# A change to a kernel

A Trainium2 kernel in raw Bass. Each change is traced through the code before it is run; then its result is given, and at the end why.

## The inputs

From the reference program:

~~~python
kernel_name = 'mk_conv_attn_hybrid_d2_conv_nhwc256_r2_bd814d'
~~~

The reference program's inputs, by name, type and shape:

~~~text
x: float32 [4, 32, 32, 128]
L0_conv_Wq: float32 [128, 128]
L0_conv_Wk: float32 [128, 128]
L0_conv_Wv: float32 [128, 128]
L0_conv_w_lr: float32 [128]
L0_conv_w_forget: float32 [128]
L0_conv_w_eta: float32 [128]
L0_conv_w1_0: float32 [128, 256]
L0_conv_w2_0: float32 [256, 128]
L0_conv_w1_1: float32 [128, 256]
L0_conv_w2_1: float32 [256, 128]
L1_attn_Wt: float32 [128, 32]
L1_attn_Wx: float32 [128, 32]
L1_attn_bh: float32 [32]
L1_attn_Wa: float32 [32, 1]
L1_attn_ba: float32 [1]
L1_ffn_Wr: float32 [128, 8]
L1_ffn_br: float32 [8]
L1_ffn_ln_g: float32 [8, 128]
L1_ffn_ln_b: float32 [8, 128]
L1_ffn_W1: float32 [8, 128, 512]
L1_ffn_b1: float32 [8, 512]
L1_ffn_W2: float32 [8, 512, 128]
L1_ffn_b2: float32 [8, 128]
~~~

## The kernel

This version passes the check below. Parts that the changes do not touch are left out, as marked.

~~~python
from contextlib import ExitStack
import concourse.bass as bass
from concourse import mybir
F32 = mybir.dt.float32
BF16 = mybir.dt.bfloat16
ALU = mybir.AluOpType
ACT = mybir.ActivationFunctionType
AX = mybir.AxisListType
B, T, C, D = 4, 32, 32, 128
S = T * C
NT = B * S // 128
DE = 256
# ... lines 13 to 15 left out
E = 8
H = 512
# ... lines 18 to 20 left out
C_ID, C_MEAN, C_GRP, C_BAND, C_EDGE, C_RANK, C_SEL = 0, 128, 256, 384, 544, 800, 808
C_ALL = C_SEL + 512
PARAMS = ("21", "11", "10", "20")
def prepare(nc, st, sb, inp, consts):
    sem = lambda name: st.enter_context(nc.semaphore(name))
# ... lines 26 to 28 left out
    with ExitStack() as ctx:
# ... lines 30 to 35 left out
        mv = ctx.enter_context(nc.sbuf_tensor("mv", [128, B, 2], F32))
# ... lines 37 to 46 left out
        load_x, load_c, load_w, load_p = sem("load_x"), sem("load_c"), sem("load_w"), sem("load_p")
# ... lines 48 to 56 left out
        with nc.Block() as block:
            @block.sync
            def _(sp):
# ... lines 60 to 63 left out
                sp.dma_start(sb["x1"][:, :, :], inp["x"].rearrange("b t c d -> (b t c) d").rearrange("(n p) d -> p n d", p=128)).then_inc(sb["load_xb"], 16)
            @block.scalar
            def _(act):
                for a, k in ((0, "L0_conv_Wq"), (128, "L0_conv_Wk"), (256, "L0_conv_Wv")):
                    act.dma_start(wcat[:, a:a + 128], inp[k]).then_inc(load_w, 16)
                for i, k in enumerate(("L0_conv_w_lr", "L0_conv_w_forget", "L0_conv_w_eta")):
                    act.dma_start(wcat[:, 384 + i:385 + i], inp[k].rearrange("(d a) -> d a", a=1)).then_inc(load_w, 16)
# ... lines 71 to 75 left out
                for g in range(T // 4):
                    act.wait_ge(xt_done, g + 1)
                    nc.scalar.copy(xf[:, 4 * g:4 * g + 4, :, :].rearrange("p t b c -> p (t b c)"), ps[g % 4][:, :]).then_inc(xf_ready, 1)
# ... lines 79 to 83 left out
                def k_turned(g):
                    act.wait_ge(qk_turned, 2 * g + 2)
                    nc.scalar.copy(sb["kf"][:, 4 * g:4 * g + 4, :].rearrange("p t n -> p (t n)"), ps[6 + g % 2][:, :]).then_inc(qk_ready, 1)
                for t in range(T):
                    act.wait_ge(proj_done, t + 1)
                    nc.scalar.copy(proj[:, t, :], ps[t % 4][:, 0:NP]).then_inc(proj_ready, 1)
# ... lines 90 to 103 left out
            def _(pe):
                cst = sb["cst"]
                ident = cst[:, C_ID:C_ID + 128]
                pe.wait_ge(load_c, 16)
                pe.wait_ge(load_x, 64)
                for t in range(T):
                    if t % 4 == 0 and t >= 16:
                        pe.wait_ge(xf_ready, t // 4 - 3)
                    i = nc.tensor.transpose(ps[(t // 4) % 4][:, 128 * (t % 4):128 * (t % 4) + 128], xs[:, t, :], ident)
# ... lines 113 to 119 left out
                pe.wait_ge(load_w, 16 * 6)
# ... lines 121 to 131 left out
                for g in range(T // 4):
# ... lines 133 to 135 left out
                    for j in range(2):
                        if g >= 2:
                            pe.wait_ge(q_copied, g - 1)
                        for i in range(4):
                            t = 4 * g + i
                            src = proj[:, t, 0:128] if j == 0 else sb["ktok"][:, t, :]
                            m = nc.tensor.transpose(ps[4 + 2 * j + g % 2][:, 128 * i:128 * i + 128], src, ident)
# ... lines 143 to 148 left out
            def _(dve):
# ... lines 150 to 157 left out
                for b in range(B):
                    i = nc.vector.bn_aggr(mv[:, b, :], bst[:, b, :, :].rearrange("p h s -> p (h s)"))
                i.then_inc(gn_chain, 1)
                dve.wait_ge(gn_chain, 2)
                nc.vector.tensor_copy(me[:, :, 0], mv[:, :, 0])
                for b in range(B):
                    i = nc.vector.scalar_tensor_tensor(out=me[:, b, 1:2], in0=mv[:, b, 0:1], scalar=mv[:, b, 0:1],
                                                       in1=mv[:, b, 1:2], op0=ALU.mult, op1=ALU.add)
# ... lines 166 to 173 left out
                nc.vector.scalar_tensor_tensor(out=gvar[:, :], in0=gvar[:, :], scalar=1e-5, in1=ge[:, :, 1],
                                               op0=ALU.add, op1=ALU.add).then_inc(gn_chain, 1)
# ... lines 176 to 181 left out
                for b in range(B):
                    nc.vector.tensor_scalar(xg[:, :, b, :], xf[:, :, b, :], grs[:, b:b + 1], gneg[:, b:b + 1],
                                            ALU.mult, ALU.add).then_inc(xg_ready, 1)
                for c in range(NCK):
                    st_ = slice(CH * c, CH * c + CH)
                    dve.wait_ge(sq_ready, c + 1)
                    nc.vector.tensor_reduce(ss[:, st_, :], squares(c).rearrange("p t (j f) -> p t j f", j=2), AX.X, ALU.add).then_inc(nrm_chain, 1)
# ... lines 189 to 197 left out
                for b in range(B):
                    nc.vector.tensor_copy(sb["coef"][:, :, b], gates[:, b, 1, :])
                    nc.vector.tensor_scalar(sb["coef"][:, :, 4 + b], gates[:, b, 0, :], -1.0, 1.0, ALU.mult, ALU.add)
# ... lines 201 to 207 left out
def learn(nc, st, sb):
    sem = lambda name: st.enter_context(nc.semaphore(name))
    with ExitStack() as ctx:
        def buf(name, shape):
            return ctx.enter_context(nc.sbuf_tensor("l_" + name, shape, F32))
# ... lines 213 to 226 left out
        def bank(name, n=1):
            return ctx.enter_context(nc.psum_tensor("lp_" + name, [128, 512 * n], F32))
# ... lines 229 to 235 left out
        wt_done, wt_ready = sem("l_wt"), sem("l_wt_ready")
# ... lines 237 to 259 left out
        def rotated(engine, forward, backward):
            forward(-1, grads=False)
            with engine.Fori(0, T - 1) as t:
# ... lines 263 to 266 left out
        with nc.Block() as block:
            @block.gpsimd
            def _(pool):
# ... lines 270 to 274 left out
                def ahead(t, k, i):
                    pool.wait_ge(em_ready, t * 3 + i)
                    pool.wait_ge(q_ready, t * 3 + i)
                    nc.gpsimd.tensor_tensor(P[k][:, :, :], P[k][:, :, :], eM[k][:, :, :], ALU.add).then_inc(p_ready, 1)
                def forward(p, grads=True, steps=True):
                    if grads:
                        ahead(p, "11", 3)
                        pool.wait_ge(q21_ready, p + 1)
                        for h in range(2):
                            pool.wait_ge(mom_ready, p * 8 + 8 + G21 + h + 1)
                            nc.gpsimd.tensor_tensor(W["21"][:, half(h), :], Q21[:, half(h), :], M["21"][:, half(h), :], ALU.add).then_inc(w_ready["21"], 1)
# ... lines 286 to 303 left out
            def _(act):
# ... lines 305 to 316 left out
                def feature(t, n, dst, width):
                    act.wait_ge(turned, t * 6 + n)
                    nc.scalar.copy(dst[:, :], ps_t[:, 0:width]).then_inc(gf_ready, 1)
                def wt(t, n, k, h):
                    act.wait_ge(wt_done, t * 6 + n + h + 1)
                    nc.scalar.copy(flat(WT[k][:, half(h), :]), wt_bank(k, h)).then_inc(wt_ready, 1)
                def masked(dst, src, ready):
                    for b in range(B):
                        i = nc.scalar.copy(dst[rows(b), b, :], src[rows(b), :])
# ... lines 326 to 332 left out
                def forward(p, grads=True, steps=True):
# ... lines 334 to 340 left out
                    nc.scalar.copy(cf[:, :], step_of(t, "coef")).then_inc(cf_in, 1)
# ... lines 342 to 352 left out
                def backward(t):
# ... lines 354 to 368 left out
                    for b in range(B):
                        i = nc.scalar.copy(km[rows(b), b, :], sb["ktok"][rows(b), bass.ds(t, 1), :].rearrange("p a n -> p (a n)"))
# ... lines 371 to 373 left out
                    nc.scalar.copy(g0c[:, :], g[0][:, :]).then_inc(g0c_ready, 1)
# ... lines 375 to 378 left out
                for k, p in (("20", ps_a), ("21", ps_t)):
                    for b in range(B):
                        i = nc.scalar.copy(W[k][:, b, :], p[:, 0:256])
# ... lines 382 to 386 left out
            def _(dve):
                def momentum(t, k, n, b):
                    dve.wait_ge(grad_done, t * 8 + n + b // 2 + 1)
                    i = nc.vector.scalar_tensor_tensor(out=M[k][:, b, :], in0=M[k][:, b, :], scalar=cf[:, b:b + 1],
                                                       in1=grad_bank(n, b // 2)[:, 256 * (b % 2):256 * (b % 2) + 256],
                                                       op0=ALU.mult, op1=ALU.add)
                    if b % 2:
                        i.then_inc(mom_ready, 1)
                def update(t, k, n, i, h):
                    dve.wait_ge(p_ready, t * 3 + i)
                    dve.wait_ge(grad_done, t * 8 + n + h + 1)
                    nc.vector.tensor_tensor(flat(W[k][:, half(h), :]), flat(P[k][:, half(h), :]), grad_bank(n, h), ALU.add).then_inc(w_ready[k], 1)
                def momentum_after(t, k, n, h):
                    nc.vector.tensor_tensor(flat(M[k][:, half(h), :]), flat(eM[k][:, half(h), :]), grad_bank(n, h), ALU.add).then_inc(mom_ready, 1)
                def slope_in(t, l):
                    dve.wait_ge(pre_ready, t * 4 + 2 * l + 2)
                    nc.vector.scalar_tensor_tensor(out=u[l][:, :], in0=aq[l][:, :], scalar=1.0, in1=ca[l][:, :],
                                                   op0=ALU.add, op1=ALU.mult).then_inc(u_ready[l], 1)
                    nc.vector.scalar_tensor_tensor(out=dd[l][:, :], in0=aq[l][:, :], scalar=1.0 / 3.0, in1=ca[l][:, :],
                                                   op0=ALU.add, op1=ALU.mult).then_inc(u_ready[l], 1)
                def slope_out(t, l):
                    dve.wait_ge(tanh_ready[l], t * 2 + 2)
                    dve.wait_ge(u_ready[l], t * 2 + 2)
                    nc.vector.scalar_tensor_tensor(out=dd[l][:, :], in0=tq[l][:, :], scalar=-1.0, in1=dd[l][:, :],
                                                   op0=ALU.add, op1=ALU.mult).then_inc(slope_ready[l], 1)
                    dve.wait_ge(slope_ready[l], t * 2 + 1)
                    nc.vector.scalar_tensor_tensor(out=gp[l][:, :], in0=th[l][:, :], scalar=0.5, in1=dd[l][:, :],
                                                   op0=ALU.mult, op1=ALU.add).then_inc(slope_ready[l], 1)
                def slope_times(t, l, p, n):
                    dve.wait_ge(slope_ready[l], t * 2 + 2)
                    dve.wait_ge(mm_done, t * 7 + n)
                    nc.vector.scalar_tensor_tensor(out=da[l][:, :], in0=gp[l][:, :], scalar=0.5, in1=p[:, 0:256],
                                                   op0=ALU.add, op1=ALU.mult).then_inc(chain, 1)
                def forward(p, grads=True, steps=True):
# ... lines 421 to 431 left out
                    if steps:
                        dve.wait_ge(mm_done, t * 7 + H1)
                        nc.vector.tensor_tensor(h1[:, :], ps_h[:, 0:128], step_of(t, "ktok"), ALU.add).then_inc(chain, 1)
                    if grads:
                        update(p, "11", G11, 3, 1)
                    if steps:
                        dve.wait_ge(chain, t * 6 + K_H1)
                        dve.wait_ge(cf_in, t + 1)
                        nc.vector.scalar_tensor_tensor(out=hv[:, :], in0=h1[:, :], scalar=cf[:, 8:9], in1=step_of(t, "vs"),
                                                       op0=ALU.mult, op1=ALU.subtract).then_inc(chain, 1)
# ... lines 442 to 449 left out
                def backward(t):
# ... lines 451 to 453 left out
                    nc.vector.scalar_tensor_tensor(out=dp[:, :], in0=ps_h[:, 0:128], scalar=cf[:, 8:9], in1=hv[:, :],
                                                   op0=ALU.mult, op1=ALU.add).then_inc(chain, 1)
# ... lines 456 to 459 left out
                    nc.vector.tensor_tensor(dh1[:, :], ps_h[:, 0:128], dp[:, :], ALU.add).then_inc(chain, 1)
# ... lines 461 to 476 left out
            def _(pe):
                ident = sb["cst"][:, C_ID:C_ID + 128]
# ... lines 479 to 490 left out
                def turn(x, width):
                    for h in range(width // 128):
                        i = nc.tensor.transpose(ps_t[:, 128 * h:128 * h + 128], x[:, 128 * h:128 * h + 128], ident)
                    i.then_inc(turned, 1)
                def turn_w(k, h):
                    for j in range(4):
                        i = nc.tensor.transpose(wt_bank(k, h)[:, 128 * j:128 * j + 128],
                                                W[k][:, 2 * h + j // 2, 128 * (j % 2):128 * (j % 2) + 128], ident)
                    i.then_inc(wt_done, 1)
# ... lines 500 to 504 left out
                def forward(p, grads=True, steps=True):
# ... lines 506 to 532 left out
                    if steps:
                        pe.wait_ge(wt_ready, t * 6 + X20 + 2)
# ... lines 535 to 549 left out
                def backward(t):
# ... lines 551 to 554 left out
                    pe.wait_ge(wt_ready, t * 6 + X21 + 2)
# ... lines 556 to 566 left out
                    pe.wait_ge(wt_ready, t * 6 + X11 + 2)
# ... lines 568 to 577 left out
                for k, p in (("20", ps_a), ("21", ps_t)):
                    for h in range(2):
                        i = nc.tensor.transpose(p[:, 128 * h:128 * h + 128], sb["first" + k][:, 128 * h:128 * h + 128], ident)
# ... lines 581 to 583 left out
def read_out(nc, st, sb, inp):
    sem = lambda name: st.enter_context(nc.semaphore(name))
    with ExitStack() as ctx:
        def buf(name, shape):
            return ctx.enter_context(nc.sbuf_tensor("r_" + name, shape, F32))
# ... lines 589 to 592 left out
        bst = buf("bst", [128, NT, 6])
        ps_a0, ps_a1 = (ctx.enter_context(nc.psum_tensor("rp_a" + n, [128, 1024], F32)) for n in "01")
        ps_h, ps_z, ps_x = (ctx.enter_context(nc.psum_tensor("rp_" + n, [128, 512], F32)) for n in "hzx")
# ... lines 596 to 604 left out
            return sb["qf"][:, n // 2, 16 * (n % 2):16 * (n % 2) + 16, :].rearrange("p t c -> p (t c)")
        with nc.Block() as block:
            @block.scalar
            def _(act):
                for k in range(N + 2):
                    if k < N:
                        act.wait_ge(a0_done, k + 1)
                        if k >= 2:
                            act.wait_ge(h_done, k - 1)
                        nc.scalar.activation(g0[k % 2][:, :], ps_a0[:, :], ACT.Gelu_apprx_tanh).then_inc(g0_ready, 1)
                    if k >= 2:
                        n = k - 2
                        act.wait_ge(a1_done, n + 1)
                        if n >= 2:
                            act.wait_ge(z_done, n - 1)
                        nc.scalar.activation(g1[n % 2][:, :], ps_a1[:, :], ACT.Gelu_apprx_tanh).then_inc(g1_ready, 1)
# ... lines 621 to 627 stand in the diff
                    m.then_inc(wm_turned, 1)
                for k in range(N + 4):
                    if k < N:
                        pe.wait_ge(wf_ready, 1)
                        if k >= 1:
                            pe.wait_ge(g0_ready, k)
                        for h in range(2):
# ... lines 635 to 640 stand in the diff
                        pe.wait_ge(g0_ready, n + 1)
                        if n >= 1:
                            pe.wait_ge(h_ready, n)
                        for h in range(2):
                            i = nc.tensor.matmul(ps_h[:, :], wf["20"][:, 128 * h:128 * h + 128], g0[n % 2][:, 512 * h:512 * h + 512],
                                                 start=h == 0, stop=h == 1)
                        i.then_inc(h_done, 1)
                    if 2 <= k <= N + 1:
                        n = k - 2
                        pe.wait_ge(wf_ready, 3)
                        pe.wait_ge(h_ready, n + 1)
                        if n >= 1:
                            pe.wait_ge(g1_ready, n)
                        for h in range(2):
                            i = nc.tensor.matmul(ps_a1[:, 512 * h:512 * h + 512], wf["11"][:, 128 * h:128 * h + 128], h1[n % 4][:, :],
                                                 start=True, stop=True)
                        i.then_inc(a1_done, 1)
                    if 3 <= k <= N + 2:
# ... lines 659 to 663 left out
                        for h in range(2):
                            i = nc.tensor.matmul(ps_z[:, :], wf["21"][:, 128 * h:128 * h + 128], g1[n % 2][:, 512 * h:512 * h + 512],
                                                 start=h == 0, stop=h == 1)
                        i.then_inc(z_done, 1)
                    if 4 <= k:
# ... lines 669 to 672 left out
                        for i in range(4):
                            m = nc.tensor.transpose(ps_x[:, 128 * i:128 * i + 128], z[n % 2][:, 128 * i:128 * i + 128], ident)
                        m.then_inc(x_done, 1)
            @block.vector
            def _(dve):
                for i, k in enumerate(order):
                    w = wm.get(k, wf[k])
                    nc.vector.tensor_reduce(w[:, :], sb["w" + k][:, :, :].rearrange("p b n -> p n b"), AX.X, ALU.add).then_inc(wf_sum, 1)
                    dve.wait_ge(wf_sum, i + 1)
                    nc.vector.tensor_scalar(w[:, :], w[:, :], 1.0 / B, None, ALU.mult).then_inc(wf_ready, 1)
                    if k in wm:
                        dve.wait_ge(wm_turned, 1 if k == "20" else 2)
                        nc.vector.tensor_copy(wf[k][:, :], ps_z[:, 0:256] if k == "20" else ps_x[:, 0:256]).then_inc(wt_copied, 1)
                for k in range(1, N + 5):
                    if k <= N:
# ... lines 688 to 692 left out
                        nc.vector.tensor_tensor(h1[n % 4][:, :], ps_h[:, :], q(n), ALU.add).then_inc(h_ready, 1)
                    if 3 <= k <= N + 2:
# ... lines 695 to 699 left out
                        nc.vector.tensor_tensor(z[n % 2][:, :], ps_z[:, :], h1[n % 4][:, :], ALU.add).then_inc(z_ready, 1)
                    if 4 <= k <= N + 3:
# ... lines 702 to 704 left out
                        x1 = sb["x1"][:, 4 * n:4 * n + 4, :].rearrange("p t f -> p (t f)")
                        nc.vector.tensor_tensor(x1, ps_x[:, :], x1, ALU.add).then_inc(x1_ready, 1)
                    if 5 <= k:
                        n = k - 5
                        dve.wait_ge(x1_ready, n + 1)
                        for i in range(4):
                            m = nc.vector.bn_stats(bst[:, 4 * n + i, :], sb["x1"][:, 4 * n + i, :])
                        m.then_inc(st_ready, 1)
                        dve.wait_ge(st_ready, n + 1)
                        for i in range(4):
                            m = nc.vector.bn_aggr(sb["mv"][:, 4 * n + i, :], bst[:, 4 * n + i, :])
                        m.then_inc(mv_ready, 1)
def attend(nc, st, sb, inp):
    sem = lambda name: st.enter_context(nc.semaphore(name))
    HALF = WIN // 2
    QL, QN = WIN - 1, (WIN - 1) + S + WIN
    R = 8
    GR = WIN // 4
    SPAN = S + WIN
    NTB = S // 128
    with ExitStack() as ctx:
        def buf(name, shape):
            return ctx.enter_context(nc.sbuf_tensor("t_" + name, shape, F32))
        xl = buf("xl", [128, NT, 128])
        xlf = buf("xlf", [128, NT * 128])
# ... lines 730 to 733 left out
        hs = [buf(f"h{i}", [128, SPAN]) for i in range(R)]
# ... lines 735 to 741 left out
        std, rstd = buf("std", [128, NT]), buf("rstd", [128, NT])
        bst = buf("bst", [128, NT, 6])
# ... lines 744 to 765 left out
        def add(ns, eng, i):
# ... lines 767 to 769 left out
            nc_out = hs[i % R][:, :].rearrange("p (g i) -> p g i", i=WIN)
# ... lines 771 to 773 left out
            ns.tensor_tensor(nc_out, qv, kv, ALU.add).then_inc(sum_ready[on_pool(i)], 1)
        with nc.Block() as block:
# ... lines 776 to 791 left out
            def _(pool):
# ... lines 793 to 804 left out
                for i in range(WIN):
                    if on_pool(i):
                        add(nc.gpsimd, pool, i)
            @block.scalar
            def _(act):
                act.wait_ge(ve, 1)
                nc.scalar.activation(std[:, :], std[:, :], ACT.Sqrt).then_inc(std_ready, 1)
                for g in range(NT // 4):
                    act.wait_ge(xl_turned, g + 1)
                    nc.scalar.copy(xlf[:, 512 * g:512 * g + 512], ps[g % 2][:, :]).then_inc(xlf_ready, 1)
                act.wait_ge(cleared, 4)
                act.wait_ge(load, 16 * 7)
                for h in range(2):
# ... lines 818 to 820 left out
                    nc.scalar.copy(kp[:, HALF + 512 * h:HALF + 512 * h + 512], ps[4 + h][:, :]).then_inc(qk_ready, 1)
                for i in range(WIN):
                    act.wait_ge(sum_ready[on_pool(i)], nth(i))
                    t0 = -starts(order[i])[1]
                    nc.scalar.activation(hs[i % R][:, t0:t0 + S], hs[i % R][:, t0:t0 + S], ACT.Tanh).then_inc(tanh_ready, 1)
                act.wait_ge(e_done, GR)
                for h in range(2):
                    nc.scalar.copy(es[:, 512 * h:512 * h + 512], ps_e[:, 512 * h:512 * h + 512]).then_inc(es_ready, 1)
                act.wait_ge(soft, 3)
                nc.scalar.activation(e[:, :, :, :], e[:, :, :, :], ACT.Exp).then_inc(exp_ready, 1)
                for n in range(NTB):
# ... lines 832 to 834 left out
                    nc.scalar.copy(at1[n % 2][:, :], ps[n % 2][:, :])
                    nc.scalar.copy(at2[n % 2][:, :], ps[2 + n % 2][0:32, :]).then_inc(at_ready, 1)
            @block.tensor
            def _(pe):
                ident = sb["cst"][:, C_ID:C_ID + 128]
                for g in range(NT // 4):
# ... lines 841 to 843 left out
                    for i in range(4):
                        m = nc.tensor.transpose(ps[g % 2][:, 128 * i:128 * i + 128], xl[:, 4 * g + i, :], ident)
                    m.then_inc(xl_turned, 1)
                pe.wait_ge(load, 16 * 7)
                pe.wait_ge(xlf_ready, NT // 4)
# ... lines 849 to 855 left out
                for r in range(GR):
                    pe.wait_ge(tanh_ready, 4 * r + 4)
                    for h in range(2):
                        for g in range(4):
                            i = 4 * r + g
                            t0 = -starts(order[i])[1] + 512 * h
                            m = nc.tensor.matmul(ps_e[32 * g:32 * g + 32, 512 * h:512 * h + 512], wag[:, r, :],
                                                 hs[i % R][:, t0:t0 + 512], start=r == 0, stop=r == GR - 1)
                    m.then_inc(e_done, 1)
                pe.wait_ge(es_ready, 2)
                for n in range(NTB):
                    m = nc.tensor.transpose(ps_e[:, 128 * n:128 * n + 128], es[:, 128 * n:128 * n + 128], ident)
# ... lines 868 to 870 left out
                for k in range(NTB + 1):
                    if k < NTB:
# ... lines 873 to 876 left out
                        for b in range(B):
                            nc.tensor.transpose(ps[n % 2][:, 128 * b:128 * b + 128], am[n % 2][:, b, 0:128], ident)
                        for b in range(B):
                            m = nc.tensor.transpose(ps[2 + n % 2][0:32, 128 * b:128 * b + 128], am[n % 2][:, b, 128:160], ident)
# ... lines 881 to 893 left out
            def _(dve):
                mv = sb["mv"]
                nc.vector.tensor_scalar(std[:, :], mv[:, :, 1], 1e-5, None, ALU.add).then_inc(ve, 1)
# ... lines 897 to 899 left out
                for n in range(NT):
                    nc.vector.tensor_scalar(xl[:, n, :], sb["x1"][:, n, :], mv[:, n, 0:1], rstd[:, n:n + 1],
                                            ALU.subtract, ALU.mult).then_inc(xl_ready, 1)
                dve.wait_ge(qk_ready, 2)
                for i in range(WIN):
                    if not on_pool(i):
                        add(nc.vector, dve, i)
# ... lines 907 to 909 left out
                for b in range(B):
                    m = nc.vector.scalar_tensor_tensor(out=e[:, :, b, :], in0=pe_[:, :, b, :], scalar=ba[:, 0:1], in1=edge,
                                                       op0=ALU.add, op1=ALU.add)
# ... lines 913 to 918 left out
                nc.vector.tensor_tensor(er, er, bc, ALU.subtract).then_inc(soft, 1)
                dve.wait_ge(exp_ready, 1)
                nc.vector.tensor_reduce(mx[:, :], er, AX.X, ALU.add).then_inc(soft, 1)
# ... lines 922 to 927 left out
                x1v = sb["x1"][:, :, :].rearrange("p (b n) f -> p b n f", b=B)
                for k in range(NTB + 3):
# ... lines 930 to 936 left out
                    if 2 <= k < NTB + 2:
                        n = k - 2
                        dve.wait_ge(v_done, n + 1)
                        nc.vector.tensor_tensor(x1v[:, :, n, :], ps[4 + n % 2][:, :].rearrange("p (b f) -> p b f", b=B),
                                                x1v[:, :, n, :], ALU.add).then_inc(x2_ready, 1)
                    if k >= 3:
                        n = k - 3
                        dve.wait_ge(x2_ready, n + 1)
                        for b in range(B):
                            m = nc.vector.bn_stats(bst[:, NTB * b + n, :], sb["x1"][:, NTB * b + n, :])
                        m.then_inc(st_ready, 1)
                        dve.wait_ge(st_ready, n + 1)
                        for b in range(B):
                            m = nc.vector.bn_aggr(mv[:, NTB * b + n, :], bst[:, NTB * b + n, :])
                        m.then_inc(mv_ready, 1)
                dve.wait_ge(mv_ready, NTB)
def experts(nc, st, sb, inp, out):
    sem = lambda name: st.enter_context(nc.semaphore(name))
    NH = H // 128
    with ExitStack() as ctx:
        def buf(name, shape, dt=F32):
            return ctx.enter_context(nc.sbuf_tensor("f_" + name, shape, dt))
# ... lines 959 to 965 stand in the diff
        m1, mk = buf("m1", [128, NT]), buf("mk", [128, NT])
# ... lines 967 to 972 stand in the diff
        w1g = [buf(f"w1g{i}", [128, H]) for i in range(2)]
        w1s, w2s = [split(f"w1s{i}", [128, H]) for i in range(2)], [split(f"w2s{i}", [128, NH, 128]) for i in range(2)]
        xs = split("xs", [128, NT * 128])
        hs = [split(f"hs{i}", [128, NH, 512]) for i in range(2)]
        w2 = [buf(f"w2{i}", [128, NH, 128]) for i in range(2)]
        hb = [buf(f"hb{i}", [128, NH]) for i in range(2)]
        hh = [buf(f"hh{i}", [128, NH, 512]) for i in range(2)]
        PRODUCTS = ((0, 0), (0, 1), (1, 0))
        ps_h = [ctx.enter_context(nc.psum_tensor(f"fp_h{i}", [128, 512], F32)) for i in range(4)]
        ps_y = [ctx.enter_context(nc.psum_tensor(f"fp_y{i}", [128, 512], F32)) for i in range(2)]
        ps_r, ps_b = (ctx.enter_context(nc.psum_tensor("fp_" + n, [128, 512], F32)) for n in "rb")
        x_hi, x_lo, w_hi, w_lo, h_hi, h_lo = (sem("f_" + n) for n in ("xhi", "xlo", "whi", "wlo", "hhi", "hlo"))
        load, load_w, stored = sem("f_load"), [sem("f_lw0"), sem("f_lw1")], sem("f_out")
        nrm, sq1 = sem("f_nrm"), sem("f_sq")
        xn_ready, xn_turned, xnf_ready = sem("f_xn"), sem("f_turn"), sem("f_xnf")
        lg_done, rt, ex_ready = sem("f_lg"), sem("f_rt"), sem("f_ex")
# ... lines 989 to 996 stand in the diff
            @block.sync
            def _(sp):
                sp.dma_start(wr[:, :], inp["L1_ffn_Wr"]).then_inc(load, 16)
                sp.dma_start(br[:, :], inp["L1_ffn_br"].partition_broadcast(128)).then_inc(load, 16)
                sp.dma_start(b2[:, :], inp["L1_ffn_b2"]).then_inc(load, 16)
                sp.dma_start(rowp[0:E, :], inp["L1_ffn_ln_g"]).then_inc(load, 16)
                sp.dma_start(rowp[E:2 * E, :], inp["L1_ffn_ln_b"]).then_inc(load, 16)
                sp.dma_start(rowp[2 * E:NROW, :], inp["L1_ffn_b1"].rearrange("e (h p) -> (e h) p", p=128)).then_inc(load, 16)
                for e in range(E):
                    if e >= 2:
                        sp.wait_ge(w_lo, 2 * (e - 1))
                        sp.wait_ge(hb_done, e - 1)
                    sp.dma_start(w1[e % 2][:, :], inp["L1_ffn_W1"][e]).then_inc(load_w[e % 2], 16)
                    sp.dma_start(w2[e % 2][:, :, :], inp["L1_ffn_W2"][e].rearrange("(h p) d -> p h d", p=128)).then_inc(load_w[e % 2], 16)
                ov = out.rearrange("b t c d -> (b t c) d").rearrange("(n p) d -> p n d", p=128)
                for n in range(NCH):
                    sp.wait_ge(y_used, 4 * (NN - NCH + n + 1))
                    sp.dma_start(ov[:, 4 * n:4 * n + 4, :], sb["x1"][:, 4 * n:4 * n + 4, :]).then_inc(stored, 16)
                sp.wait_ge(stored, 16 * NCH)
            @block.scalar
            def _(act):
                act.wait_ge(nrm, 1)
                nc.scalar.activation(std[:, :], std[:, :], ACT.Sqrt).then_inc(sq1, 1)
                act.wait_ge(nrm, 5)
                nc.scalar.activation(s2[:, :], v2[:, :], ACT.Sqrt).then_inc(sq1, 1)
                for g in range(NT // 4):
                    act.wait_ge(xn_turned, g + 1)
# ... lines 1024 to 1031 stand in the diff
                    if n >= 2:
                        act.wait_ge(h_lo, 2 * (n - 1))
                    for h in range(NH):
                        act.wait_ge(h_done, NH * n + h + 1)
                        nc.scalar.activation(hh[n % 2][:, h, :], ps_h[h][:, :], ACT.Gelu, bias=hb[e % 2][:, h:h + 1]).then_inc(h_ready, 1)
                    if n >= 2:
                        act.wait_ge(y_done, n - 1)
                    for a in range(2):
# ... lines 1040 to 1048 stand in the diff
                    pool.wait_ge(w_ready, e + 1)
                    pool.wait_ge(load_w[e % 2], 32 * (e // 2 + 1))
                    if e >= 2:
                        pool.wait_ge(y_done, NCH * (e - 1))
                    for i, (w, ws) in enumerate(((w1g, w1s), (w2, w2s))):
                        w, (hi, lo) = w[e % 2], ws[e % 2]
                        w, hi, lo = (x[(slice(None),) * (2 + i)] for x in (w, hi, lo))
# ... lines 1056 to 1061 stand in the diff
                pe.wait_ge(load, 96)
                nc.tensor.transpose(ps_b[:, 0:NROW], rowp[:, :], ident[0:NROW, 0:NROW]).then_inc(col_done, 1)
                for g in range(NT // 4 + 1):
                    if g < NT // 4:
                        if g >= 2:
# ... lines 1067 to 1108 stand in the diff
                            if n >= 1:
                                pe.wait_ge(h_ready, NH * (n - 1) + h + 1)
                            for i, (a, c) in enumerate(PRODUCTS):
# ... lines 1112 to 1121 stand in the diff
                        pe.wait_ge(h_lo, 2 * (n + 1))
                        if n >= 2:
                            pe.wait_ge(y_used, 4 * (n - 1))
                        for i in range(4):
                            for h in range(NH):
                                for j, (a, c) in enumerate(PRODUCTS):
# ... lines 1128 to 1133 stand in the diff
                def prepare_w(e):
                    if e >= 2:
                        dve.wait_ge(w_lo, 2 * (e - 1))
                    dve.wait_ge(load_w[e % 2], 32 * (e // 2 + 1))
# ... lines 1138 to 1144 stand in the diff
                dve.wait_ge(nrm, 2)
                nc.vector.tensor_tensor(v2[:, :], r1[:, :], r1[:, :], ALU.mult).then_inc(nrm, 1)
                dve.wait_ge(nrm, 3)
                nc.vector.tensor_tensor(v2[:, :], v2[:, :], mv[:, :, 1], ALU.mult).then_inc(nrm, 1)
                dve.wait_ge(nrm, 4)
                nc.vector.tensor_scalar(v2[:, :], v2[:, :], 1e-5, None, ALU.add).then_inc(nrm, 1)
                dve.wait_ge(sq1, 2)
                nc.vector.reciprocal(r12[:, :], s2[:, :]).then_inc(nrm, 1)
                dve.wait_ge(nrm, 6)
# ... lines 1154 to 1166 stand in the diff
                dve.wait_ge(col_ready, 1)
                prepare_w(0)
                for g in range(NT // 4):
# ... lines 1170 to 1175 stand in the diff
                    i.then_inc(rt, 1)
                    dve.wait_ge(rt, step[0])
                def per_tile(v):
                    return v.rearrange("p (n a) -> p n a", a=1).to_broadcast([128, NT, E])
                def per_expert(v):
                    return v.rearrange("p (a e) -> p a e", a=1).to_broadcast([128, NT, E])
# ... lines 1182 to 1188 stand in the diff
                link(nc.vector.tensor_tensor(key[:, :, :], key[:, :, :], rank, ALU.mult))
                link(nc.vector.tensor_reduce(mk[:, :], key[:, :, :], AX.X, ALU.max))
                link(nc.vector.tensor_tensor(sel[:, :, :], key[:, :, :], per_tile(mk[:, :]), ALU.is_ge))
                link(nc.vector.scalar_tensor_tensor(out=lg2[:, :, :], in0=sel[:, :, :], scalar=-3.0e38, in1=lg[:, :, :],
                                                    op0=ALU.mult, op1=ALU.add))
                link(nc.vector.tensor_reduce(mk[:, :], lg2[:, :, :], AX.X, ALU.max))
                link(nc.vector.tensor_tensor(key[:, :, :], lg2[:, :, :], per_tile(mk[:, :]), ALU.is_ge))
                link(nc.vector.tensor_tensor(key[:, :, :], key[:, :, :], rank, ALU.mult))
                link(nc.vector.tensor_tensor(ex[:, :, :], lg[:, :, :], per_tile(m1[:, :]), ALU.subtract))
                link(nc.vector.tensor_reduce(mk[:, :], key[:, :, :], AX.X, ALU.max))
                link(nc.vector.tensor_tensor(key[:, :, :], key[:, :, :], per_tile(mk[:, :]), ALU.is_ge))
                link(nc.vector.tensor_tensor(sel[:, :, :], sel[:, :, :], key[:, :, :], ALU.add))
                dve.wait_ge(ex_ready, 1)
                nc.vector.tensor_tensor(ex[:, :, :], ex[:, :, :], sel[:, :, :], ALU.mult).then_inc(shares, 1)
                dve.wait_ge(shares, 1)
                nc.vector.tensor_reduce(m1[:, :], ex[:, :, :], AX.X, ALU.add).then_inc(shares, 1)
                dve.wait_ge(shares, 2)
                nc.vector.reciprocal(m1[:, :], m1[:, :]).then_inc(shares, 1)
# ... lines 1207 to 1215 stand in the diff
                            dve.wait_ge(h_hi, 2 * k + a + 1)
                            nc.vector.tensor_tensor(hs[k % 2][1][:, 2 * a:2 * a + 2, :], hh[k % 2][:, 2 * a:2 * a + 2, :],
                                                    hs[k % 2][0][:, 2 * a:2 * a + 2, :], ALU.subtract).then_inc(h_lo, 1)
                    if k == 0:
                        continue
                    n = k - 1
# ... lines 1222 to 1232 stand in the diff
                    for i in range(4):
                        j = 4 * (n % NCH) + i
                        nc.vector.scalar_tensor_tensor(out=sb["x1"][:, j, :], in0=ps_y[n % 2][:, 128 * i:128 * i + 128],
                                                       scalar=sel[:, j, e:e + 1], in1=sb["x1"][:, j, :],
                                                       op0=ALU.mult, op1=ALU.add).then_inc(y_used, 1)
def build(nc, inp, consts, out, stop=None, dbg=None):
    with ExitStack() as st:
        sb = {}
        def alloc(name, shape, dt=F32, stack=st):
            sb[name] = stack.enter_context(nc.sbuf_tensor("s_" + name, shape, dt))
        alloc("cst", [128, C_ALL])
        alloc("x1", [128, NT, 128])
        alloc("mv", [128, NT, 2])
        sb["load_xb"] = st.enter_context(nc.semaphore("load_xb"))
        mem = st.enter_context(ExitStack())
# ... lines 1248 to 1279 left out
def shape_constants():
# ... lines 1281 to 1292 left out
    c[:, C_RANK:C_RANK + E] = E - np.arange(E)
# ... lines 1294 to 1314 left out
~~~

## The check

Each version is built for the chip and then run in the instruction-level simulator with its race detector on. The run must end, and the outputs must be finite and agree with the reference within bounds. A version can fail by a data race, a semaphore race, a deadlock, NaN or inf, wrong values, a read of memory that it has not written, or a refusal by the build. The simulator fills memory that was never written with NaN and refuses most reads of bytes that still belong to an earlier tile. The race detector takes semaphore waits and drains, with what follows from them, as order. Queue order serves between TensorE's matmuls and transposes, except in the row-tile case below; on another engine it does not order a compute instruction's write after an earlier compute instruction's read, whatever the distance. It also counts as data races, when nothing orders them, two engines on one PSUM bank and 32-partition quadrant, reads included; two matmuls from different row tiles of one tiling mode into one bank and quadrant; and two Pool instructions in which different Q7 cores both read or both write the same 16 partitions, the cores being counted from each operand's start partition. A wait on an engine's compute instruction covers its earlier compute instructions. Most reads of SBUF or PSUM bytes last written under another tensor's name are refused, padding included.

## Change 1, to the kernel above

~~~diff
--- before.py
+++ after.py
@@ -621,7 +621,7 @@
             @block.tensor
             def _(pe):
                 ident = sb["cst"][:, C_ID:C_ID + 128]
-                for i, k, p in ((2, "20", ps_z), (4, "21", ps_x)):
+                def turn_mean(i, k, p):
                     pe.wait_ge(wf_ready, i)
                     for h in range(2):
                         m = nc.tensor.transpose(p[:, 128 * h:128 * h + 128], wm[k][:, 128 * h:128 * h + 128], ident)
@@ -635,6 +635,10 @@
                             i = nc.tensor.matmul(ps_a0[:, 512 * h:512 * h + 512], wf["10"][:, 128 * h:128 * h + 128], q(k),
                                                  start=True, stop=True)
                         i.then_inc(a0_done, 1)
+                    if k == 0:
+                        turn_mean(2, "20", ps_z)
+                    if k == 1:
+                        turn_mean(4, "21", ps_x)
                     if 1 <= k <= N:
                         n = k - 1
                         pe.wait_ge(wt_copied, 1)
@@ -959,7 +963,7 @@
         def split(name, shape):
             return [buf(name + part, shape, BF16) for part in ("_hi", "_lo")]
         std, r1, v2, s2, r12 = (buf(n, [128, NT]) for n in ("std", "r1", "v2", "s2", "r12"))
-        xn = buf("xn", [128, 4, 128])
+        xn = buf("xn", [128, 8, 128])
         xnf = buf("xnf", [128, NT * 128])
         wr, br = buf("wr", [128, E]), buf("br", [128, E])
         lg, key, sel, ex, lg2 = (buf(n, [128, NT, E]) for n in ("lg", "key", "sel", "ex", "lg2"))
@@ -967,6 +971,7 @@
         wt8 = buf("wt8", [E, NT * 128])
         b2 = buf("b2", [E, 128])
         NROW = 2 * E + E * NH
+        HB = NT * E
         rowp, colp = buf("rowp", [NROW, 128]), buf("colp", [128, NROW])
         lng, lnb, b1t = colp[:, 0:E], colp[:, E:2 * E], colp[:, 2 * E:NROW].rearrange("p (e h) -> p e h", h=NH)
         w1 = [buf(f"w1{i}", [128, H]) for i in range(2)]
@@ -989,8 +994,8 @@
         wt_done, wt_ready, bt_done, bt_used = sem("f_wt"), sem("f_wtr"), sem("f_bt"), sem("f_btu")
         w_ready, hb_done, hb_ready = sem("f_w"), sem("f_hbd"), sem("f_hb")
         h_done, h_ready, y_done, y_used = sem("f_h"), sem("f_hr"), sem("f_y"), sem("f_yu")
-        col_done, col_ready, lg_copied = sem("f_cold"), sem("f_col"), sem("f_lgc")
-        xn_used, shares = sem("f_xnu"), sem("f_shares")
+        col_done, col_ready = sem("f_cold"), sem("f_col")
+        shares = sem("f_shares")
         NCH = S * B // 512
         NN = E * NCH
         with nc.Block() as block:
@@ -1024,8 +1029,6 @@
                     nc.scalar.copy(xnf[:, 512 * g:512 * g + 512], ps_y[g % 2][:, :]).then_inc(xnf_ready, 1)
                     act.wait_ge(xnf_ready, g + 1)
                     nc.scalar.copy(xs[0][:, 512 * g:512 * g + 512], xnf[:, 512 * g:512 * g + 512]).then_inc(x_hi, 1)
-                act.wait_ge(rt, 12)
-                nc.scalar.activation(ex[:, :, :], ex[:, :, :], ACT.Exp).then_inc(ex_ready, 1)
                 for n in range(NN):
                     e = n // NCH
                     act.wait_ge(hb_ready, e + 1)
@@ -1040,9 +1043,12 @@
                         act.wait_ge(h_ready, NH * n + 2 * a + 2)
                         nc.scalar.copy(hs[n % 2][0][:, 2 * a:2 * a + 2, :], hh[n % 2][:, 2 * a:2 * a + 2, :]).then_inc(h_hi, 1)
                     if n == 0:
-                        for g in range(NT // 4):
-                            act.wait_ge(wt_done, g + 1)
-                            nc.scalar.copy(wt8[:, 512 * g:512 * g + 512], ps_y[g % 2][0:E, :]).then_inc(wt_ready, 1)
+                        act.wait_ge(rt, 12)
+                        nc.scalar.activation(ex[:, :, :], ex[:, :, :], ACT.Exp).then_inc(ex_ready, 1)
+                    if 1 < n <= NT // 4 + 1:
+                        g = n - 2
+                        act.wait_ge(wt_done, g + 1)
+                        nc.scalar.copy(wt8[:, 512 * g:512 * g + 512], ps_r[0:E, :]).then_inc(wt_ready, 1)
             @block.gpsimd
             def _(pool):
                 for e in range(E):
@@ -1056,6 +1062,11 @@
                         nc.gpsimd.tensor_copy(hi, w).then_inc(w_hi, 1)
                         pool.wait_ge(w_hi, 2 * e + i + 1)
                         nc.gpsimd.tensor_tensor(lo, w, hi, ALU.subtract).then_inc(w_lo, 1)
+                    if e == 0:
+                        for a in range(2):
+                            pool.wait_ge(h_hi, a + 1)
+                            nc.gpsimd.tensor_tensor(hs[0][1][:, 2 * a:2 * a + 2, :], hh[0][:, 2 * a:2 * a + 2, :],
+                                                    hs[0][0][:, 2 * a:2 * a + 2, :], ALU.subtract).then_inc(h_lo, 1)
             @block.tensor
             def _(pe):
                 ident = sb["cst"][:, C_ID:C_ID + 128]
@@ -1067,42 +1078,43 @@
                             pe.wait_ge(xnf_ready, g - 1)
                         for i in range(4):
                             pe.wait_ge(xn_ready, 4 * g + i + 1)
-                            m = nc.tensor.transpose(ps_y[g % 2][:, 128 * i:128 * i + 128], xn[:, i, :], ident)
-                            m.then_inc(xn_used, 1) if i < 3 else m.then_inc(xn_turned, 1)
+                            m = nc.tensor.transpose(ps_y[g % 2][:, 128 * i:128 * i + 128], xn[:, 4 * (g % 2) + i, :], ident)
+                        m.then_inc(xn_turned, 1)
                     if g >= 1:
                         pe.wait_ge(xnf_ready, g)
                         for n in range(4 * g - 4, 4 * g):
                             m = nc.tensor.matmul(ps_r[:, E * n:E * n + E], xnf[:, 128 * n:128 * n + 128], wr[:, :], start=True, stop=True)
                 m.then_inc(lg_done, 1)
-                def turn_weights():
+                def hidden_bias(e):
+                    pe.wait_ge(load_w[e % 2], 32 * (e // 2 + 1))
+                    pe.wait_ge(col_ready, 1)
+                    for h in range(NH):
+                        m = nc.tensor.matmul(ps_r[:, HB + h:HB + h + 1], w1[e % 2][:, 128 * h:128 * h + 128], lnb[:, e:e + 1], start=True, stop=True)
+                    m.then_inc(hb_done, 1)
+                def turn_weights(g):
                     pe.wait_ge(rt, 16)
-                    for g in range(NT // 4):
-                        if g >= 2:
-                            pe.wait_ge(wt_ready, g - 1)
-                        for i in range(4):
-                            m = nc.tensor.transpose(ps_y[g % 2][0:E, 128 * i:128 * i + 128], sel[:, 4 * g + i, :], ident)
-                        m.then_inc(wt_done, 1)
+                    if g >= 1:
+                        pe.wait_ge(wt_ready, g)
+                    for i in range(4):
+                        m = nc.tensor.transpose(ps_r[0:E, 128 * i:128 * i + 128], sel[:, 4 * g + i, :], ident)
+                    m.then_inc(wt_done, 1)
                 def output_bias(g):
-                    pe.wait_ge(wt_ready, NT // 4)
+                    pe.wait_ge(wt_ready, g + 1)
                     if g >= 1:
                         pe.wait_ge(bt_used, g)
                     for i in range(4):
                         n = 4 * g + i
                         m = nc.tensor.matmul(ps_b[:, 128 * i:128 * i + 128], wt8[:, 128 * n:128 * n + 128], b2[:, :], start=True, stop=True)
                     m.then_inc(bt_done, 1)
-                pe.wait_ge(lg_copied, 1)
+                hidden_bias(0)
                 for k in range(NN + 1):
                     if k < NN:
                         n, e = k, k // NCH
-                        if n % NCH == 0:
-                            pe.wait_ge(load_w[e % 2], 32 * (e // 2 + 1))
-                            pe.wait_ge(col_ready, 1)
-                            if e >= 1:
-                                pe.wait_ge(hb_ready, e)
-                            for h in range(NH):
-                                m = nc.tensor.matmul(ps_r[:, h:h + 1], w1[e % 2][:, 128 * h:128 * h + 128], lnb[:, e:e + 1], start=True, stop=True)
-                            m.then_inc(hb_done, 1)
-                            pe.wait_ge(w_lo, 2 * e + 1)
+                        if n % NCH == 0 and e >= 1:
+                            pe.wait_ge(hb_ready, e)
+                            pe.wait_ge(wt_ready, min(NT // 4, NCH * e - 1))
+                            hidden_bias(e)
+                        pe.wait_ge(w_lo, 2 * e + 1)
                         if e == 0:
                             pe.wait_ge(x_lo, n + 1)
                         for h in range(NH):
@@ -1112,10 +1124,6 @@
                                 m = nc.tensor.matmul(ps_h[h][:, :], w1s[e % 2][a][:, 128 * h:128 * h + 128],
                                                      xs[c][:, 512 * (n % NCH):512 * (n % NCH) + 512], start=i == 0, stop=i == 2)
                             m.then_inc(h_done, 1)
-                    if k == 0:
-                        turn_weights()
-                    if 1 <= k <= NT // 4:
-                        output_bias(k - 1)
                     if k >= 1:
                         n, e = k - 1, (k - 1) // NCH
                         pe.wait_ge(w_lo, 2 * e + 2)
@@ -1128,6 +1136,11 @@
                                     m = nc.tensor.matmul(ps_y[n % 2][:, 128 * i:128 * i + 128], hs[n % 2][a][:, h, 128 * i:128 * i + 128],
                                                          w2s[e % 2][c][:, h, :], start=(h, j) == (0, 0), stop=(h, j) == (NH - 1, 2))
                         m.then_inc(y_done, 1)
+                    if 2 <= k < NT // 4 + 2:
+                        output_bias(k - 2)
+                    if 1 <= k <= NT // 4:
+                        pe.wait_ge(hb_ready, k // NCH + 1)
+                        turn_weights(k - 1)
             @block.vector
             def _(dve):
                 mv = sb["mv"]
@@ -1138,7 +1151,7 @@
                     nc.vector.tensor_scalar(w1g[e % 2][:, :], w1[e % 2][:, :], lng[:, e:e + 1], None, ALU.mult).then_inc(w_ready, 1)
                 def prepare_b(e):
                     dve.wait_ge(hb_done, e + 1)
-                    nc.vector.tensor_tensor(hb[e % 2][:, :], ps_r[:, 0:NH], b1t[:, e, :], ALU.add).then_inc(hb_ready, 1)
+                    nc.vector.tensor_tensor(hb[e % 2][:, :], ps_r[:, HB:HB + NH], b1t[:, e, :], ALU.add).then_inc(hb_ready, 1)
                 nc.vector.tensor_scalar(std[:, :], mv[:, :, 1], 1e-5, None, ALU.add).then_inc(nrm, 1)
                 dve.wait_ge(sq1, 1)
                 nc.vector.reciprocal(r1[:, :], std[:, :]).then_inc(nrm, 1)
@@ -1154,13 +1167,9 @@
                 nc.vector.tensor_tensor(r12[:, :], r12[:, :], r1[:, :], ALU.mult).then_inc(nrm, 1)
                 dve.wait_ge(nrm, 7)
                 for n in range(NT):
-                    if n >= 4:
-                        g, i = (n - 4) // 4, (n - 4) % 4
-                        if i < 3:
-                            dve.wait_ge(xn_used, 3 * g + i + 1)
-                        else:
-                            dve.wait_ge(xn_turned, g + 1)
-                    nc.vector.tensor_scalar(xn[:, n % 4, :], sb["x1"][:, n, :], mv[:, n, 0:1], r12[:, n:n + 1],
+                    if n >= 8 and n % 4 == 0:
+                        dve.wait_ge(xn_turned, (n - 8) // 4 + 1)
+                    nc.vector.tensor_scalar(xn[:, n % 8, :], sb["x1"][:, n, :], mv[:, n, 0:1], r12[:, n:n + 1],
                                             ALU.subtract, ALU.mult).then_inc(xn_ready, 1)
                 dve.wait_ge(col_done, 1)
                 nc.vector.tensor_copy(colp[:, :], ps_b[:, 0:NROW]).then_inc(col_ready, 1)
@@ -1170,6 +1179,7 @@
                     dve.wait_ge(x_hi, g + 1)
                     nc.vector.tensor_tensor(xs[1][:, 512 * g:512 * g + 512], xnf[:, 512 * g:512 * g + 512],
                                             xs[0][:, 512 * g:512 * g + 512], ALU.subtract).then_inc(x_lo, 1)
+                prepare_b(0)
                 step = [0]
                 def link(i):
                     step[0] += 1
@@ -1182,7 +1192,6 @@
                 rank = per_expert(sb["cst"][:, C_RANK:C_RANK + E])
                 dve.wait_ge(lg_done, 1)
                 link(nc.vector.tensor_tensor(lg[:, :, :], ps_r[:, 0:NT * E].rearrange("p (n e) -> p n e", e=E), per_tile(s2[:, :]), ALU.mult))
-                dve.sem_inc(lg_copied, 1)
                 link(nc.vector.tensor_tensor(lg[:, :, :], lg[:, :, :], per_expert(br[:, :]), ALU.add))
                 link(nc.vector.tensor_reduce(m1[:, :], lg[:, :, :], AX.X, ALU.max))
                 link(nc.vector.tensor_tensor(key[:, :, :], lg[:, :, :], per_tile(m1[:, :]), ALU.is_ge))
@@ -1207,9 +1216,9 @@
                 dve.wait_ge(shares, 3)
                 nc.vector.tensor_tensor(sel[:, :, :], ex[:, :, :], per_tile(m1[:, :]), ALU.mult).then_inc(rt, 1)
                 for k in range(NN + 1):
-                    if k % NCH == 0 and k < NN:
+                    if k % NCH == 0 and 0 < k < NN:
                         prepare_b(k // NCH)
-                    if k < NN:
+                    if 0 < k < NN:
                         if k >= 2:
                             dve.wait_ge(y_done, k - 1)
                         for a in range(2):
@@ -1222,11 +1231,14 @@
                     e = n // NCH
                     if n % NCH == 1 and e + 1 < E:
                         prepare_w(e + 1)
-                    if n < NT // 4:
-                        dve.wait_ge(bt_done, n + 1)
-                        x = sb["x1"][:, 4 * n:4 * n + 4, :].rearrange("p n f -> p (n f)")
+                    if 2 <= n < NT // 4 + 2:
+                        g = n - 2
+                        dve.wait_ge(bt_done, g + 1)
+                        dve.wait_ge(y_used, 4 * g + 4)
+                        x = sb["x1"][:, 4 * g:4 * g + 4, :].rearrange("p n f -> p (n f)")
                         nc.vector.tensor_tensor(x, ps_b[:, :], x, ALU.add).then_inc(bt_used, 1)
-                        dve.wait_ge(bt_used, n + 1)
+                    if NCH <= n < 2 * NCH:
+                        dve.wait_ge(bt_used, n - NCH + 1)
                     dve.wait_ge(y_done, n + 1)
                     if n >= NCH:
                         dve.wait_ge(y_used, 4 * (n - NCH + 1))
~~~

### Trace

**Step 1. The diff, hunk by hunk.**
- read_out PE: the two mean transposes into `ps_z` and `ps_x` move into the k loop (`wm_turned`, `wf_ready`).
- experts buffers: `xn` grows from 4 to 8 slots; `HB = NT * E` is added; `lg_copied` and `xn_used` go.
- ACT: Exp moves to the end of n == 0; the `wt8` copies spread over n = 2..9 and read `ps_r`.
- Pool: computes `hs[0][1]` for n = 0 and increments `h_lo`.
- PE: `xn` slots by g % 2; `hidden_bias(e)` writes `ps_r[:, HB:]`; `turn_weights(g)` and `output_bias(g)` are spread over k.
- DVE: `prepare_b` reads `ps_r` at HB, and `prepare_b(0)` comes early; `xn` waits change; the k = 0 `h_lo` work is dropped; bias adds move to n = 2..9.

**Step 2. Constants.** NT = 4·1024/128 = 32, NT//4 = 8, NCH = 4096/512 = 8, NN = 64, NH = 4, HB = 256. `ps_r` has 512 fp32 columns, so 256..259 are inside its one bank. `xn` grows from 2048 to 4096 bytes per partition, which is small.

**Step 3. Can read_out stall?** At k = 0 PE issues a0(0) after `wf_ready` 1, then `turn_mean(2, "20", ps_z)`. DVE waits `wm_turned` 1 after its "20" sums, copies, and goes on to the rest of `order`. At k = 1 PE needs `g0_ready` 1 (ACT after a0(0)), then `wf_ready` 4, which DVE reaches once the first copy is done. h(0) follows under `pe.wait_ge(wt_copied, 1)`. The z and x waits at k = 3 and 4 are in left-out lines that the diff does not touch. Nothing printed stalls here.

**Step 4. `xn` with eight slots.** DVE at n = 8 writes slot 0 after `xn_turned` 1, which follows the four transposes of slots 0..3. n = 12 waits for 2 (slots 4..7), and n = 28 waits for 6. PE reads slot 4·(g % 2) + i = n % 8 after `xn_ready` 4g+i+1. Writes and reads are ordered in both directions.

**Step 5. `ps_r` shared by logits, hidden bias and turned weights.** Does PE write the bank while DVE reads it? `hidden_bias(0)` follows the logit matmuls. DVE's first read is `prepare_b(0)` after `hb_done` 1, and its logit read comes later. The next PE write is `turn_weights(0)` at k = 1, behind `rt` 16 and `hb_ready` 1. No overlap at the start.

**Step 6. Early chain, for deadlock.** `hidden_bias(0)` needs `col_ready` 1, which DVE gives after the `xn` loop; that loop needs only `xn_turned`. `prepare_b(0)` gives `hb_ready` 1. PE k = 0 needs `w_lo` 1 and `x_lo` 1, both fed by earlier DVE work. ACT n = 0 does its gelus, gives `h_hi` 1 and 2, then waits `rt` 12. Counting `link` calls, the subtract into `ex` is the twelfth, so Exp sees finished data. DVE's wait on `ex_ready` is met, and `rt` reaches 16. The start runs.

**Step 7. `h_lo` with two producers.** Pool gives two increments for n = 0; DVE gives two for k = 1 after `h_hi` 3 and 4. PE's y(0) waits `h_lo` ≥ 2. Is DVE's k = 1 pair ordered after Pool's pair? ACT n = 1 does not wait on `h_lo` (`if n >= 2`). PE h(1) waits for `w_lo` 1, Pool's first low part only. DVE at k = 1 has no `y_done` wait before its pair. So on paper DVE's pair can meet PE's wait before Pool's pair has run, and nothing orders the two. This is a possible semaphore race. In ordinary timing Pool, started at `h_hi` 1, probably finishes while DVE is still in routing.

**Step 8. The weight turns over k = 1..7.** PE iteration k calls `turn_weights(k - 1)`, which for g ≥ 1 waits `wt_ready` ≥ g. ACT iteration n ends with the copy g = n − 2 and raises `wt_ready` to n − 1.
- k = 2: h(2), y(1), then `output_bias(0)` with `wt_ready` 1, from ACT n = 2. That needs h(2), already issued, plus `h_lo` 2 and `y_done` 1. Then `turn_weights(1)` runs.
- k = 3: `output_bias(1)` needs `wt_ready` 2 (ACT n = 3) and `bt_used` 1 (DVE n = 2, behind `bt_done` 1 and `y_used` 4). Met.
- k = 7: h(7), y(6), `output_bias(5)` with `wt_ready` 6 from ACT n = 7; then `turn_weights(6)` with `wt_ready` 6, raising `wt_done` to 7.
The values keep pace through k = 7, with the copy always in the ACT iteration numbered as PE's own k.

**Step 9. The expert boundary, k = 8.** Here n % NCH == 0 and e = 1, so PE runs, before h(8):
`pe.wait_ge(hb_ready, e)` (1, met), then `pe.wait_ge(wt_ready, min(NT // 4, NCH * e - 1))`, which is min(8, 7) = 7, then `hidden_bias(1)`.
Who raises `wt_ready` to 7? The copy g = 6, in ACT iteration n = 8. Up to n = 7 ACT has made six copies (g = 0..5), so the value is 6.
ACT n = 8 begins with `act.wait_ge(hb_ready, e + 1)`, e = 1, so `hb_ready` ≥ 2. The copy stands at the end of that iteration, after the gelus, which also wait `h_done` for h(8).
`hb_ready` 2 comes from DVE's `prepare_b(1)`, which waits `hb_done` ≥ 2. That increment comes from `hidden_bias(1)`, behind the PE wait.
The cycle is PE (`wt_ready` 7) → ACT n = 8 (`hb_ready` 2) → DVE `prepare_b(1)` (`hb_done` 2) → PE.

**Step 10. Does anything break the cycle?** `wt_ready` is incremented only in the ACT copy line. `hb_ready` is incremented only in `prepare_b`, and `hb_done` only in `hidden_bias`. The Trainium skill's overview page says that each engine has its own instruction stream and that engines synchronise only through semaphores; the PSUM page gives ScalarE's queue as strict FIFO, so the late copy cannot overtake the `hb_ready` wait. On PE the only reordering the skill allows is an LDWEIGHTS pulled ahead, while matmuls stay in order. The cycle therefore holds on every schedule.

**Step 11. Remaining places.** `turn_weights(7)` at k = 8 would wait `hb_ready` 2, consistent if reached. Bias adds read `x1` after `y_used` 4g+4, and the second expert waits `bt_used` n − NCH + 1; these are ordered. Pool's new operands are all SBUF, so its lack of a PSUM port does not matter.

**Step 12. Weighing.** Two faults stand. The `h_lo` wait that Pool or DVE can meet depends on schedule and on how the detector judges it. The wait for `wt_ready` 7 at k = 8 cannot be met on any schedule: the count that PE asks for is one more than ACT can give before expert 1's bias exists. The forecast is a hang in experts at the first expert boundary, with the `h_lo` semaphore race as the lesser alternative.

Verdict before the run: it deadlocks (chance of passing: 3 in 100).

### Result

The version failed with a semaphore race.

~~~text
SemaphoreRace: DVE (I-8516) increments semaphore 208:f_hlo from 2 to 3 and is not ordered after PE (I-3921)'s wait for it >= 2, which can be met by Pool (I-3702) (incremented it to 1), Pool (I-3704) (incremented it to 2) and also by Pool (I-3702) (incremented it to 1) and this update: on hardware the wait may pass after either.
~~~

## Trying a fix

Step 7 found it: DVE's I-8516 is k = 1's increment of f_hlo from 2 to 3, unordered with PE's I-3921 wait for 2 and Pool's I-3702 and I-3704. DVE must first wait for Pool's pair. Step 9's separate deadlock needs the copies one ACT iteration earlier.

~~~diff
--- before.py
+++ after.py
@@ -1046,6 +1046,6 @@
                         act.wait_ge(rt, 12)
                         nc.scalar.activation(ex[:, :, :], ex[:, :, :], ACT.Exp).then_inc(ex_ready, 1)
-                    if 1 < n <= NT // 4 + 1:
-                        g = n - 2
+                    if 1 <= n <= NT // 4:
+                        g = n - 1
                         act.wait_ge(wt_done, g + 1)
                         nc.scalar.copy(wt8[:, 512 * g:512 * g + 512], ps_r[0:E, :]).then_inc(wt_ready, 1)
@@ -1220,4 +1220,6 @@
                         prepare_b(k // NCH)
                     if 0 < k < NN:
+                        if k == 1:
+                            dve.wait_ge(h_lo, 2)
                         if k >= 2:
                             dve.wait_ge(y_done, k - 1)
~~~

DVE's first increment now follows both of Pool's, which need only w_hi, w_lo and h_hi progress, so no cycle forms. Copy g = 6 now runs in ACT n = 7 after turn_weights(6) at PE k = 7, so wt_ready reaches 7 before hidden_bias(1). Copy 7 follows hb_ready 2 through turn_weights(7), keeping the ps_r accesses apart. No memory is added. An ordering fault in left-out lines remains the main risk. Chance of passing: 87 in 100.

The patched version failed with a data race.

~~~text
RaceCondition: Single-core race (core 0)
READ(f_sel) without proper synchronization with prior op WRITE(f_sel) which is DVE instruction #1504, but this READ is only synchronized with DVE instructions through #1503.
Prior Instruction I-8514 : DVE TensorTensor wait:S[f_shares]>=3 out=[dt.float32@f_sel_set:[[256, 128], [1, 256]]] in=[dt.float32@f_ex_set:[[256, 128], [1, 256]], dt.float32@f_m1_set:[[32, 128], [1, 32], [0, 8]]] op=AluOpType.mult  update:S[f_rt]++1
[cut]
~~~

### A second try, on top of the first

The run no longer reports the f_hlo race; a data race it hid now shows. I-8514, DVE #1504, is the final multiply writing sel and raising rt to 16. The unsynchronised reader is cut from the message. It is likely DVE's own n = 0 update, which takes `sel[:, j, e:e + 1]` as scalar. Change 1 moved the bias add, and with it the wait for `bt_done`, to n >= 2. That wait had ordered the first update through PE's rt 16. Now PE raises `y_done` to 1 before `turn_weights(0)`, so it proves nothing about sel; DVE's queue does not make the write complete either, and the wait for shares 3 reaches only #1503. From n = 1 on, `y_done` follows the turn. DVE needs a wait for rt 16, placed right behind the write so that it covers every later DVE read.

~~~diff
--- before.py
+++ after.py
@@ -1216,4 +1216,5 @@
                 dve.wait_ge(shares, 3)
                 nc.vector.tensor_tensor(sel[:, :, :], ex[:, :, :], per_tile(m1[:, :]), ALU.mult).then_inc(rt, 1)
+                dve.wait_ge(rt, 16)
                 for k in range(NN + 1):
                     if k % NCH == 0 and 0 < k < NN:
~~~

The n = 0 update now follows the completed sel write. The count is right: fifteen links and this multiply give rt 16, the value PE also waits for. The wait needs only DVE's issued instruction, so it adds no cycle. Copies one iteration earlier keep wt_ready at 7 for the boundary. The remaining risk is another ordering that the moved bias add used to supply. Chance of passing: 88 in 100.

The patched version passed the check.

The run confirms that the three edits together pass; no chip ran them. They cure the two reported races. The forecast hang was never met, so the copy hunk is not proven alone. "DVE must first wait" is too strong: a semaphore of Pool's own would also separate the counts. Pool's pair also needs `pool.wait_ge(w_ready, e + 1)` and `load_w`. The pass gives up the overlap of DVE's low parts at k = 1 with Pool's.

## Why change 1 failed

An increment that could meet a wait in place of one that the wait counted is safe only when it is ordered after that wait or after the increments counted. Before the change, DVE alone raised this semaphore, in tile order. On a chip, PE could read the half of `hs[0][1]` that Pool had not yet written.

The second race follows the check's rule that a DVE write is ordered before a later DVE read only through a wait or a drain. Its reader is cut from the message; that it is DVE's n = 0 update is inferred from the printed code, where PE's read of `sel` waits for `rt` 16. Among the paths that had supplied such a wait are the bias add's wait, which the second try names, and `turn_weights()`, which stood before y(0) on PE, so that the first `y_done` implied it too. The change moved both. The Trainium skill's VectorE page reports stale scalar operands between consecutive instructions, and says that one DVE instruction in between removes this. DVE's subtractions at k = 1 stand in between, so harm here is less likely.

The trace in hindsight. Step 7 found the race with the right values, then weakened it: "In ordinary timing Pool ... probably finishes". Step 12 ranked it below the hang as dependent on schedule. The check judges missing order: the failing run had the harmless order, Pool first, and was still refused. Tile 0's wait and DVE's k = 1 increment also come long before k = 8, so the race is met first.

The hang of steps 9 and 10 recounts correctly: six copies by n = 7 against a wait for 7. No run reached it. The first try removed it unseen: `if 1 <= n <= NT // 4:` with `g = n - 1` gives seven copies by n = 7, and the patched version ends.

No step asked what orders DVE's first read of `sel` as a scalar after its own write. Step 1 listed both of these moves, and step 11 called the bias adds and the second expert's waits ordered without looking at n = 0. The second run reported the race on `sel`, and the wait for `rt` 16 was enough to pass.

To carry over. When part of a counted stream of increments moves to another engine, check that each wait on the shared semaphore can be met by only one set of increments. If a wait can be met by another set as well, because nothing orders the second producer after that wait or after the increments it counts, count it as a failure of this check whatever the likely timing. When a wait or its producer moves later, list every read that it used to order, those of the engine's own writes included.
